# A change to a kernel

A Trainium2 kernel in raw Bass. Each change is traced through the code before it is run; then its result is given, and at the end why.

## The inputs

From the reference program:

~~~python
kernel_name = 'mk_gnn_resnorm_d4_gnn_r64_a272b0'
~~~

The reference program's inputs, by name, type and shape:

~~~text
x: float32 [100000, 48]
src: int32 [50000]
dst: int32 [50000]
edge_attr_48: float32 [50000, 48]
edge_type_8: int32 [50000]
edge_weight: float32 [50000]
edge_weight1: float32 [50000, 1]
L0_gnn_eps: float32 [1]
L2_gnn_weight1: float32 [8, 48, 48]
L2_gnn_weight2: float32 [8, 48, 48]
L2_gnn_bias1: float32 [48]
L2_gnn_bias2: float32 [48]
L3_gnn_theta_w: float32 [48, 48]
L3_gnn_theta_b: float32 [48]
L3_gnn_phi_w: float32 [48, 48]
L3_gnn_phi_b: float32 [48]
~~~

## The kernel

This version passes the check below. Parts that the changes do not touch are left out, as marked.

~~~python
import concourse.bass as bass
from concourse import mybir
from contextlib import ExitStack
F32, I32, F16, BF16 = mybir.dt.float32, mybir.dt.int32, mybir.dt.float16, mybir.dt.bfloat16
ALU, ACT, AX = mybir.AluOpType, mybir.ActivationFunctionType, mybir.AxisListType
N, E, F, R = 100000, 50000, 48, 8
P, T = 128, 4
GE = P * T
U = 4
LU = (4, 4, 2)
NG = -(-E // (GE * U)) * U
NT = NG // U
# ... lines 13 to 16 left out
HP = 125
LINE = N // HP
# ... lines 19 to 22 left out
ROWS = 20
CHUNKS = LINE // ROWS
MAIN = HP // 16 * 16
assert HP * LINE == N and ROWS * CHUNKS == LINE and CHUNKS % U == 0
# ... lines 27 to 29 left out
XL = RS + F
# ... lines 31 to 43 left out
def wait(eng, sem, value):
    if not isinstance(value, int) or value > 0:
        eng.wait_ge(sem, value)
class Chain:
    def __init__(self, eng, sem, per):
        self.eng, self.sem, self.per = eng, sem, per
    def turn(self, n):
        self.base, self.count = n * self.per, 0
        return self
    def then(self, ins):
        ins.then_inc(self.sem, 1)
        self.count += 1
        assert self.count <= self.per
        self.eng.wait_ge(self.sem, self.base + self.count)
    def last(self):
        assert self.count == self.per, (self.count, self.per)
# ... lines 60 to 63 left out
    def sem(self, name):
        self.made.append(self.enter_context(self.nc.semaphore(name)))
        return self.made[-1]
# ... lines 67 to 74 left out
def mid(ap, rows):
    return ap.unsqueeze(2).to_broadcast([ap.shape[0], rows, F])
def gnn(nc, a, out):
    ctx = ExitStack()
    with ctx:
# ... lines 80 to 83 left out
        def sem(name):
            return ctx.enter_context(nc.semaphore(name))
# ... lines 86 to 115 left out
        bias2c = sb("bias2c", [P, F])
# ... lines 117 to 143 left out
        def col(ap, g):
            return ap[:, bass.ds(g * T, T)]
        def rows(table, g, base=0):
            return table[bass.ds(g * GE + base, GE), :].rearrange("(p t) f -> p (t f)", t=T)
        def cells(table, g, base, c0, c1):
            return table[bass.ds(g * GE + base, GE), c0:c1].rearrange("(p t) f -> p t f", t=T)
# ... lines 150 to 176 left out
            def part(work, i, s, k, end=None):
                if (end is not None and k <= end) or (end is None and not begun(i, s, k)):
                    return
                work(*back(i, s, k))
# ... lines 181 to 185 left out
        turns, turns_of, back, begun, part, drained = loops(U)
# ... lines 187 to 200 left out
        def gather(s, table, dst, width, col0=0):
            for t in range(T):
                yield nc.gpsimd.indirect_dma_start(
                    out=dst[s][:, t, 0:width], out_offset=None, in_=table,
                    in_offset=bass.IndirectOffsetOnAxis(ap=ib[s][:, col0 + t:col0 + t + 1], axis=0))
# ... lines 206 to 218 left out
        def put_list(sp, row0, w, base, packed, s_lw, g):
# ... lines 220 to 222 left out
            sp.dma_start(lists[row0:row0 + w, bass.ds(at, GE)], packed[:, :]).then_inc(s_lw, 16)
        early = ctx.enter_context(ExitStack())
        xdst = early.enter_context(nc.sbuf_tensor("xdst", [P, NG * T * F], F32))
        def dst_rows(g):
            return xdst[:, bass.ds(g * (T * F), T * F)].rearrange("p (t f) -> p t f", f=F)
# ... lines 228 to 231 left out
        node_pos = fr("node_pos", [HP, LINE, 2])
# ... lines 233 to 238 left out
        above = fr("above", [HP, HP])
        ends = [fr(f"ends{b}", [NG, GE + GE // 2]) for b in range(2)]
        with ExitStack() as scope:
            def sc(name, shape, dt=F32):
                return scope.enter_context(nc.sbuf_tensor(name, shape, dt))
            dr, dp, dn, kind = (sc(n, [NG, GE], I32) for n in ("dr", "dp", "dn", "kind"))
            at_i, one_i, steps_i = sc("at_i", [NG, GE], I32), sc("one_i", [P, GE], I32), sc("steps_i", [P, LINE], I32)
            dst, nxt, kind_c, ei, whole_i = (sc(n, [P, NC], I32) for n in ("dst", "nxt", "kind_c", "ei", "whole_i"))
            norm_c, t1, over = (sc(n, [P, NC]) for n in ("norm_c", "t1", "over"))
            same, keepr, penr = (sc(n, [NG, GE]) for n in ("same", "keepr", "penr"))
            hot = [sc(f"hot{r}", [NG, GE]) for r in range(R)]
            firsts = [sc(f"firsts{b}", [1, 256]) for b in range(2)]
            carry = sc("carry", [NG, 1])
# ... lines 252 to 259 left out
            with nc.Block() as block:
# ... lines 261 to 315 left out
                def _(dve):
                    dc = Chain(dve, s_chain, 38).turn(0)
# ... lines 318 to 384 left out
                    dc.then(nc.vector.tensor_scalar(bias2c[:, :], bias2[:, :], 0.0, None, ALU.max))
                    dc.then(nc.vector.tensor_reduce(bm[:, :], bias2c[:, :], AX.X, ALU.add))
                    dc.then(nc.vector.tensor_scalar(bm[:, :], bm[:, :], 1.0 / F, None, ALU.mult))
                    dc.then(nc.vector.tensor_scalar(bias2c[:, :], bias2c[:, :], bm[:, :], None, ALU.subtract))
# ... lines 389 to 395 left out
        def fetch_dst(g, done):
            for t in range(T):
                k = g * T + t
                nc.gpsimd.indirect_dma_start(
                    out=xdst[:, k * F:(k + 1) * F], out_offset=None, in_=a["x"],
                    in_offset=bass.IndirectOffsetOnAxis(ap=dstc[:, k:k + 1], axis=0)).then_inc(done, 16)
        with Scope(nc) as scope:
            def sc(name, shape, dt=F32):
                return scope.enter_context(nc.sbuf_tensor(name, shape, dt))
            zeros = sc("zeros", [P, ZW])
            flat_lists = lists.rearrange("k l -> (k l)").rearrange("(q l) -> q l", l=LZ)
            hot_no = [sc(f"hot_no{b}", [P, T, P], F16) for b in range(2)]
            hot_at = [sc(f"hot_at{b}", [P, T, LINE], F16) for b in range(2)]
            marks = [sc(f"marks{b}", [P, T]) for b in range(2)]
            run_end_c = sc("run_end_c", [P, NG * T])
            upto, ones = sc("upto", [HP, LINE]), sc("ones", [HP, HALF])
            below_line = sc("below_line", [HP, 1])
            psC = [bank[b][0:HP, 0:HALF] for b in range(2)]
            psO = bank[2][0:HP, 0:1]
            rest, line_pos, high_pos = sc("rest", [P, NG * T * 5]), sc("line_pos", [HP, LINE]), sc("high_pos", [HP, LINE], BF16)
# ... lines 416 to 419 left out
            with nc.Block() as block:
# ... lines 421 to 465 left out
                def _(pe):
                    def add(i, b, first=False, final=False):
                        pe.wait_ge(s_hots, i * 2 + b + 1)
                        pe.sem_inc(pe_turn, 1)
                        for t in range(T):
                            for h in range(2):
                                last = nc.tensor.matmul(psC[h], hot_no[b][:, t, 0:HP], hot_at[b][:, t, h * HALF:(h + 1) * HALF],
# ... lines 473 to 476 left out
                    with pe.Fori(1, NG // 2 - 1) as i:
                        for b in range(2):
                            add(i, b)
                    add(NG // 2 - 1, 0)
                    add(NG // 2 - 1, 1, final=True)
                    pe.wait_ge(s_upto, 2)
                    nc.tensor.matmul(psO, above[:, :], upto[:, LINE - 1:LINE], start=True, stop=True).then_inc(s_below, 1)
                @block.vector
                def _(dve):
                    fin, term = Chain(dve, s_fin, 4).turn(0), Chain(dve, s_term, 4).turn(0)
                    nc.vector.memset(zeros[:, :], 0.0).then_inc(s_zeros, 1)
                    fin.then(nc.vector.memset(ones[:, :], 1.0))
                    def compare(i, b):
                        g = i * 2 + b
                        wait(dve, s_count, g - 1)
                        nc.vector.tensor_tensor(hot_no[b][:, :, :], steps_h[:, 0:P].unsqueeze(1).to_broadcast([P, T, P]), col(line_no, g).unsqueeze(2).to_broadcast([P, T, P]), ALU.is_equal)
                        dve.wait_ge(s_mark, g + 1)
                        for t in range(T):
                            last = nc.vector.tensor_scalar(hot_at[b][:, t, :], steps_h[:, :], marks[b][:, t:t + 1], None, ALU.is_equal)
                        last.then_inc(s_hots, 1)
                    for i in range(2):
                        for b in range(2):
                            compare(i, b)
                    with dve.Fori(2, NG // 2) as i:
                        for b in range(2):
                            compare(i, b)
                    dve.wait_ge(s_fixed, 1)
                    term.then(nc.vector.tensor_copy(fixed3[:, 0, :], fixed[:, 0:NG * T * 5]))
                    term.then(nc.vector.tensor_tensor(rest[:, :], fixed[:, 0:NG * T * 5], fixed3[:, 0, :], ALU.subtract))
                    term.then(nc.vector.tensor_copy(fixed3[:, 1, :], rest[:, :]))
                    term.then(nc.vector.tensor_tensor(rest[:, :], rest[:, :], fixed3[:, 1, :], ALU.subtract))
                    nc.vector.tensor_copy(fixed3[:, 2, :], rest[:, :])
                    term.last()
                    dve.wait_ge(s_count, NG)
                    nc.vector.tensor_tensor_scan(upto[:, 0:HALF], ones[:, :], psC[0], 0.0, ALU.mult, ALU.add).then_inc(s_upto, 1)
                    dve.wait_ge(s_upto, 1)
                    nc.vector.tensor_tensor_scan(upto[:, HALF:LINE], ones[:, :], psC[1], upto[:, HALF - 1:HALF], ALU.mult, ALU.add).then_inc(s_upto, 1)
                    dve.wait_ge(s_below, 1)
                    dve.wait_ge(s_upto, 2)
                    nc.vector.tensor_copy(below_line[:, :], psO).then_inc(s_upto, 1)
                    dve.wait_ge(s_upto, 3)
                    fin.then(nc.vector.tensor_scalar(upto[:, :], upto[:, :], below_line[:, 0:1], None, ALU.add))
                    for h in range(2):
                        half_line = slice(h * HALF, (h + 1) * HALF)
                        ins = nc.vector.scalar_tensor_tensor(out=line_pos[:, half_line], in0=psC[h], scalar=0.0, in1=upto[:, half_line], op0=ALU.is_gt, op1=ALU.mult)
                    fin.then(ins)
                    fin.then(nc.vector.tensor_copy(high_pos[:, :], line_pos[:, :]))
                    nc.vector.tensor_copy(node_pos[:, :, 0], high_pos[:, :])
                    nc.vector.tensor_tensor(node_pos[:, :, 1], line_pos[:, :], high_pos[:, :], ALU.subtract)
                    fin.last()
        counting.close()
        with Scope(nc) as scope:
            def sc(name, shape, dt=F32):
# ... lines 530 to 541 stand in the diff
            turns_n = CHUNKS // U
            halves = (slice(0, MAIN), slice(MAIN, HP))
            xv = a["x"].rearrange("(p c r) f -> p c (r f)", p=HP, c=CHUNKS)
            tv = node_rows.rearrange("(p c r) w -> p c (r w)", p=HP, c=CHUNKS)
            ov = out.rearrange("(p c r) f -> p c (r f)", p=HP, c=CHUNKS)
            with nc.Block() as block:
                @block.sync
                def _(sp):
                    def store(i, s):
                        n = i * U + s
                        sp.wait_ge(s_x3, n + 1)
                        sp.wait_ge(s_pc, n + 1)
                        for lines in halves:
# ... lines 555 to 574 stand in the diff
                    def load(i, s):
                        n = i * U + s
                        wait(act, s_c1, n - U + 1)
                        wait(act, s_xc, n - U + 1)
                        for lines in halves:
                            act.dma_start(nx[s][lines, :, :].rearrange("p r f -> p (r f)"), xv[lines, bass.ds(n, 1)].rearrange("p c w -> p (c w)")).then_inc(s_nx[s], 16)
                    def keep_x(i, s):
                        act.wait_ge(s_nx[s], 32 * i + 32)
                        wait(act, s_tw[s], 32 * i)
                        nc.scalar.copy(wt[s][:, :, 0:F], nx[s][:, :, :]).then_inc(s_xc, 1)
                    def ends_of(i, s):
                        nc.scalar.copy(wt[s][:, :, NW - 2:NW], node_pos[:, bass.ds((i * U + s) * ROWS, ROWS), :]).then_inc(s_pc, 1)
                    def body(i, s, end=None):
                        part(load, i, s, 0, end)
                        part(keep_x, i, s, 3, end)
                        part(lambda *at: square(*at, s_c1, s_q1), i, s, 3, end)
                        part(lambda *at: root(*at, s_v3, s_s3, nu3, ns3, 1.0 / F), i, s, 4, end)
# ... lines 592 to 597 stand in the diff
                @block.gpsimd
                def _(pool):
                    for g in range(EARLY, NG):
                        fetch_dst(g, s_late)
# ... lines 602 to 620 stand in the diff
                        dve.wait_ge(s_v3, n + 1)
                        ch[6].turn(n)
# ... lines 623 to 629 stand in the diff
                        dve.wait_ge(s_v1, n + 1)
                        ch[3].turn(n)
                        ch[3].then(nc.vector.reciprocal(nr1[:, :], ns1[:, :]))
                        ch[3].then(nc.vector.scalar_tensor_tensor(out=nu2[:, :], in0=nu1[:, :], scalar=c2[0:HP, :], in1=nr1[:, :], op0=ALU.mult, op1=ALU.mult))
                        nc.vector.tensor_tensor(nv2[:, :], nu2[:, :], nr1[:, :], ALU.mult).then_inc(s_v2, 1)
                        ch[3].then(nc.vector.tensor_scalar(nr1[:, :], nr1[:, :], c[0:HP, :], None, ALU.mult))
                    def fourth_of(i, s):
                        n, b = i * U + s, s % 2
# ... lines 638 to 647 stand in the diff
                        dve.wait_ge(s_v2, n + 1)
                        ch[4].turn(n)
# ... lines 650 to 657 stand in the diff
                        part(sum1, i, s, 0, end)
                        part(third, i, s, 1, end)
                        part(second, i, s, 0, end)
                        part(fourth_of, i, s, 1, end)
                        part(second_rows, i, s, 0, end)
                    drained(dve, body, 1, turns_n)
        front.close()
        with Scope(nc) as scope:
            def st(name, w, n=2):
                return slots(name, [P, T, w], n=n, scope=scope)
            gb, efb = st("gb", NW, U), st("efb", F, U)
            msg, act0, tb = st("msg0_", F), st("act0_", MW), st("tb", PW, U)
            rec = slots("rec", [P, K3, T, 6], BF16, scope=scope)
            chosen = slots("chosen", [P, T, GE], BF16, n=2, scope=scope)
            packed = slots("packed", [6, GE], n=2, scope=scope)
            fl = slots("fl", [P, T], scope=scope)
            base = slots("base", [1, 1], I32, n=U, scope=scope)
            ey, ed, eq = (scope.enter_context(nc.sbuf_tensor(n, [P, T, F], F32)) for n in ("ey", "ed", "eq"))
            wl, em, eu, er, es, place = (
                scope.enter_context(nc.sbuf_tensor(n, [P, T], F32)) for n in ("wl", "em", "eu", "er", "es", "place"))
            psT, psR, psC = bank[0:2], [wide(z, MW) for z in bank[2:4]], bank[4:6]
            s_g = [sem(f"a_g{s}") for s in range(U)]
            s_ef, s_kb = ([scope.sem(f"a_{n}{s}") for s in range(U)] for n in ("ef", "kb"))
            s_tbw = [scope.sem(f"a_tbw{s}") for s in range(U)]
            s_lsw, s_fw = ([scope.sem(f"a_{n}{s}") for s in range(U)] for n in ("lsw", "fw"))
            (s_stage, s_add, s_fl, s_relu, s_m1, s_cols, s_scan, s_rows, s_sum, s_cr, s_rec, s_hot, s_pack, s_packed, s_lw,
             s_tb, s_weight, s_epi, s_evar, s_estd, s_kt) = (scope.sem(f"a_{n}") for n in (
                 "stage", "add", "fl", "relu", "m1", "cols", "scan", "rows", "sum", "cr", "rec", "hot", "pack", "packed",
                 "lw", "tb", "weight", "epi", "evar", "estd", "kt"))
            s_zero, s_centred = scope.sem("a_zero"), scope.sem("a_centred")
            with nc.Block() as block:
                @block.sync
                def _(sp):
                    for s in range(U):
                        sp.dma_start(kb[s][PW:MW, :], a["keep_tail"]).then_inc(s_kt, 16)
                    def load(i, s):
                        g = i * U + s
                        wait(sp, s_add, g - U + 1)
                        sp.dma_start(flat(efb[s]), a["edge"][:, bass.ds(g * T * F, T * F)]).then_inc(s_ef[s], 16)
                        wait(sp, s_scan, g - U + 1)
                        sp.dma_start(kb[s][0:2 * F, :], edge_keep[0:1, bass.ds(g * GE, GE)].to_broadcast([2 * F, GE])).then_inc(s_kb[s], 16)
                        sp.dma_start(kb[s][2 * F:PW, :], edge_keep[0:1, bass.ds(g * GE, GE)]).then_inc(s_kb[s], 16)
                    def store(i, s):
                        g, b = i * U + s, s % 2
                        sp.wait_ge(s_fl, g + 1)
                        sp.dma_start(onehot[R:R + 1, bass.ds(g * GE, GE)].rearrange("o (p t) -> (o p) t", t=T), fl[s][:, :]).then_inc(s_fw[s], 16)
                        sp.wait_ge(s_tb, g + 1)
                        sp.dma_start(cells(upper_rows, g, 1, 0, PW), tb[s][:, :, :]).then_inc(s_tbw[s], 16)
                    def store_list(i, s):
                        g = i * U + s
                        sp.wait_ge(s_packed, g + 1)
                        put_list(sp, 0, 6, base[s], packed[s % 2], s_lw, g)
                    def body(i, s, end=None):
# ... lines 711 to 720 left out
                def _(act):
# ... lines 722 to 725 left out
                    def root(s_in, n, s_done, to, of, scale):
                        act.wait_ge(s_in, n + 1)
                        nc.scalar.activation(to[:, :], of[:, :], ACT.Sqrt, bias=lneps[:, :], scale=scale).then_inc(s_done, 1)
                    def record(i, s):
# ... lines 730 to 735 left out
                        nc.scalar.copy(rec[s][:, :, :, 1:6], fixed3[:, :, bass.ds(g * T * 5, T * 5)].rearrange("p k (t w) -> p k t w", w=5)).then_inc(s_rec, 1)
# ... lines 737 to 749 left out
                    def relued(i, s):
# ... lines 751 to 756 left out
                        nc.scalar.copy(act0[b][:, :, 2 * F:MW], fl[s][:, :].unsqueeze(2).to_broadcast([P, T, 3])).then_inc(s_relu, 1)
                        record(i, s)
                    def run_squares(i, s):
                        act.wait_ge(s_centred, i * U + s + 1)
                        for t in range(T):
                            last = nc.scalar.activation(eq[:, t, :], ed[:, t, :], ACT.Square, accum_out=eu[:, t:t + 1])
# ... lines 763 to 815 left out
                def _(dve):
                    weight, epi = Chain(dve, s_weight, 1), Chain(dve, s_epi, 3)
# ... lines 818 to 820 left out
                    def run_end(i, s):
# ... lines 822 to 826 left out
                        epi.then(nc.vector.tensor_reduce(em[:, :], ey[:, :, :], AX.X, ALU.add))
                        nc.vector.scalar_tensor_tensor(out=ed[:, :, :], in0=mid(em[:, :], T), scalar=-1.0 / F, in1=ey[:, :, :], op0=ALU.mult, op1=ALU.add).then_inc(s_centred, 1)
                    def run_end_x1(i, s):
# ... lines 830 to 838 left out
                        epi.then(nc.vector.reciprocal(er[:, :], es[:, :]))
                        nc.vector.tensor_tensor(tb[s][:, :, 0:F], ed[:, :, :], mid(er[:, :], T), ALU.mult).then_inc(s_tb, 1)
                        epi.last()
                    def body(i, s):
# ... lines 843 to 852 left out
                        nc.vector.tensor_tensor(act0[b][:, :, F:2 * F], gb[s][:, :, F:2 * F], mid(wl[:, :], T), ALU.mult).then_inc(s_m1, 1)
# ... lines 854 to 908 left out
        def run_lines(dve, made):
            now, before, after = made[0][0:3]
            (ends, firsts, places, carry), (s_places, s_chain, s_line, s_first, s_carry, s_out) = run_tiles, run_marks
            dc = Chain(dve, s_chain, 16).turn(0)
# ... lines 913 to 997 left out
        def second_stage(scope, tag, lo, turns_n, psH, carried):
# ... lines 999 to 1021 left out
            s_o = [sem(f"{tag}o{s}") for s in range(U)]
            (s_ones, s_cols, s_xT, s_h, s_h1, s_m, s_mw, s_scan2, s_scan3, s_rows, s_rc, s_d, s_dT, s_th,
             s_x2, s_x3, s_xo, s_y4, s_own) = (se(n) for n in (
# ... lines 1025 to 1027 left out
            def sync_part(sp):
                def load(i, s):
# ... lines 1030 to 1036 left out
                    sp.dma_start(xT[s][XB:RK, :], onehot[:, bass.ds(o * GE, GE)]).then_inc(s_oh[s], 16)
                    wait(sp, s_mw, g - U + 1)
                    sp.dma_start(nb[s][:, :], a["norm_row"][bass.ds(o * GE, GE)].partition_broadcast(F)).then_inc(s_nb[s], 16)
                    wait(sp, s_scan2, g - U + 1)
                    sp.dma_start(kb[s][0:F, :], edge_keep[0:1, bass.ds(o * GE, GE)].to_broadcast([F, GE])).then_inc(s_kb[s], 16)
                    wait(sp, s_scan3, g - U + 1)
                    sp.dma_start(kp[s][RS:XL, :], edge_keep[1:2, bass.ds(o * GE, GE)].to_broadcast([F, GE])).then_inc(s_kp[s], 16)
# ... lines 1044 to 1051 left out
                def store_x3(i, s):
                    sp.wait_ge(s_x3, i * U + s + 1)
# ... lines 1054 to 1059 left out
                def finish():
                    for s in range(U):
                        for done in (s_x2w, s_rtw, s_x3w):
                            sp.wait_ge(done[s], 16 * turns_n)
                sp.wait_ge(s_ones, 1)
                return body, finish
            def scalar_part(act):
                def square(k, i, s):
# ... lines 1068 to 1070 left out
                    nc.scalar.activation(q[:, :, :], d[:, :, :], ACT.Square).then_inc(s_sq[k], 1)
                def root(k, i, s):
                    m, u, r, std = few[k]
                    act.wait_ge(s_var[k], i * U + s + 1)
                    nc.scalar.activation(std[:, :], u[:, :], ACT.Sqrt, bias=(eps100 if k == 2 else lneps)[:, :], scale=1.0 / F).then_inc(s_std[k], 1)
# ... lines 1076 to 1111 left out
            def pool_part(pool, after):
                bound = pool.to_reg(N - 1)
                def scatter(i, s):
                    pool.wait_ge(s_xo, i * U + s + 1)
                    pool.sem_inc(pool_turn, 1)
                    for t in range(T):
                        nc.gpsimd.indirect_dma_start(
                            out=out, out_offset=bass.IndirectOffsetOnAxis(ap=ob[s][:, t:t + 1], axis=0),
                            in_=xo[s][:, t, :], in_offset=None, bounds_check=bound, oob_is_err=False).then_inc(s_o[s], 16)
                def body(i, s, end=None):
                    part(scatter, i, s, after, end)
                def finish():
                    for s in range(U):
                        pool.wait_ge(s_o[s], turns_n * 16 * T)
                return body, finish
            def tensor_part(pe):
# ... lines 1128 to 1143 left out
                def cols_d(i, s):
                    g = i * U + s
                    pe.wait_ge(s_x3, g + 1)
# ... lines 1147 to 1166 left out
                def sums(i, s):
# ... lines 1168 to 1172 left out
                    for t in range(T):
                        last = nc.tensor.matmul(psR[:, t, 0:XL], slot(sc[b], t), mixer[:, :], start=True, stop=True)
# ... lines 1175 to 1185 left out
            def vector_part(dve):
                ln = {k: Chain(dve, s_ln[k], n) for k, n in ((2, 1), (3, 3), (4, 2))}
                if not carried:
                    for b in range(2):
                        nc.vector.memset(sc[b][32:RS, :], 1.0)
# ... lines 1191 to 1193 left out
                def center(k):
                    y, d, q = big[k]
                    m, u, r, std = few[k]
                    ln[k].then(nc.vector.tensor_reduce(m[:, :], y[:, :, :], AX.X, ALU.add))
                    nc.vector.scalar_tensor_tensor(out=d[:, :, :], in0=mid(m[:, :], T), scalar=-1.0 / F, in1=y[:, :, :], op0=ALU.mult, op1=ALU.add).then_inc(s_cen[k], 1)
                def spread_of(k, i, s):
# ... lines 1200 to 1202 left out
                    nc.vector.tensor_reduce(u[:, :], q[:, :, :], AX.X, ALU.add).then_inc(s_var[k], 1)
                def scaled(k, i, s, to):
# ... lines 1205 to 1208 left out
                    ln[k].then(nc.vector.reciprocal(r[:, :], std[:, :]))
                    return nc.vector.tensor_tensor(to, d[:, :, :], mid(r[:, :], T), ALU.mult)
# ... lines 1211 to 1225 left out
                def add_up(i, s):
# ... lines 1227 to 1231 left out
                    start = 0.0 if not carried and not begun(i, s, 1) else sc[1 - b][0:F, GE - 1:GE]
                    nc.vector.tensor_tensor_scan(sc[b][0:F, :], kb[s][0:F, :], mw[b][:, :], start, ALU.mult, ALU.add).then_inc(s_scan2, 1)
                def highest(i, s):
# ... lines 1235 to 1239 left out
                    start = 0.0 if not carried and not begun(i, s, 1) else sc[1 - b][RS:XL, GE - 1:GE]
                    nc.vector.tensor_tensor_scan(sc[b][RS:XL, :], kp[s][RS:XL, :], psM[RS:XL, :], start, ALU.add, ALU.max).then_inc(s_scan3, 1)
# ... lines 1242 to 1248 left out
                def norm3_end(i, s):
# ... lines 1250 to 1252 left out
                    scaled(3, i, s, x3d[s][:, :, :]).then_inc(s_x3, 1)
# ... lines 1254 to 1260 left out
                def norm4_end(i, s):
                    g = i * U + s
                    wait(dve, s_o[s], i * 16 * T)
# ... lines 1264 to 1285 left out
        def drain(body, turns_n, depth):
            for j in range(depth):
                body(turns_n + j // U, j % U, j)
        sc = slots("sc", [XL, GE], n=2)
# ... lines 1290 to 1355 left out
        def level(k, table):
# ... lines 1357 to 1362 left out
            with Scope(nc) as scope:
# ... lines 1364 to 1374 left out
                ds = st("ds", F, U) if k == 1 else None
# ... lines 1376 to 1382 left out
                s_g, s_o = ([sem(f"l{k}_{n}{s}") for s in range(U)] for n in ("g", "o"))
                s_ltw, s_yw = se("ltw", 2), se("yw", 2)
                (s_stage, s_msg, s_cols, s_scan, s_rows, s_cr, s_rec, s_hot, s_pack, s_packed, s_lw, s_lt, s_y0, s_ds, s_pl) = (se(n) for n in ("stage", "msg", "cols", "scan", "rows", "cr", "rec", "hot", "pack", "packed", "lw",
                                          "lt", "y0", "ds", "pl"))
                with nc.Block() as block:
                    @block.sync
                    def _(sp):
                        n = turns_of(sp, k)
                        def load(i, s):
# ... lines 1392 to 1394 left out
                            sp.dma_start(lc[s][:, :, :], lists[row0:row0 + held_rows, bass.ds(g * GE + 1, GE)].rearrange("r (p t) -> p r t", t=T)).then_inc(s_lc[s], 16)
                        def load_keep(i, s):
# ... lines 1397 to 1399 left out
                            sp.dma_start(kb[s][0:2 * F, :], list_keep[k][0:1, bass.ds(g * GE, GE)].to_broadcast([2 * F, GE])).then_inc(s_kb[s], 16)
                            if k < 2:
                                sp.dma_start(kb[s][2 * F:PW, :], list_keep[k][0:1, bass.ds(g * GE, GE)]).then_inc(s_kb[s], 16)
# ... lines 1403 to 1442 left out
                    def _(act):
# ... lines 1444 to 1450 left out
                        def record(i, s):
                            g, b = i * U + s, s % 2
                            act.wait_ge(s_g[s], (i + 1) * 16 * gathers)
                            if k < 2:
                                wait(act, s_pack, g - U + 1)
                                if k == 1:
                                    wait(act, s_o[s], i * 16 * T)
# ... lines 1458 to 1494 left out
                    def _(pool):
# ... lines 1496 to 1505 left out
                        def scatter(i, s):
# ... lines 1507 to 1510 left out
                            for t in range(T):
                                nc.gpsimd.indirect_dma_start(
                                    out=deep_sum[0], out_offset=bass.IndirectOffsetOnAxis(ap=ob[s][:, t:t + 1], axis=0),
                                    in_=ds[s][:, t, :], in_offset=None, bounds_check=bound, oob_is_err=False).then_inc(s_o[s], 16)
# ... lines 1515 to 1519 left out
                        if k == 1:
                            for s in range(U):
                                pool.wait_ge(s_o[s], n * 16 * T)
# ... lines 1523 to 1551 left out
                    def _(dve):
                        n = turns_of(dve, k)
                        def message(i, s):
# ... lines 1555 to 1557 left out
                            if k < 2:
                                nc.vector.tensor_scalar(msg[b][:, :, 2 * F:MW], gp[s][:, :, 2 * F:PW].to_broadcast([P, T, 3]), 0.0, None, ALU.is_gt)
# ... lines 1560 to 1565 left out
                            nc.vector.tensor_tensor(msg[b][:, :, 0:2 * F], gp[s][:, :, 0:2 * F], lc[s][:, 2, :].unsqueeze(2).to_broadcast([P, T, 2 * F]), ALU.mult).then_inc(s_msg, 1)
                        def run_end(i, s):
# ... lines 1568 to 1572 left out
                            if k < 2:
# ... lines 1574 to 1577 left out
                                if k == 1:
                                    wait(dve, s_o[s], i * 16 * T)
                                    nc.vector.tensor_tensor(ds[s][:, :, :], lt[b][:, :, 0:F], lt[b][:, :, F:2 * F], ALU.add).then_inc(s_ds, 1)
# ... lines 1581 to 1604 left out
        def steps():
            C = LU[2]
# ... lines 1607 to 1620 left out
            with Scope(nc) as scope:
                def st(name, n=2):
                    return slots(name, [P, T, F], n=n, scope=scope)
                gb, rbuf, msg, ds, ad = st("ugb"), st("urb"), st("umsg"), st("uds"), st("uad")
# ... lines 1625 to 1632 left out
                s_g, s_o = ([sem(f"u_{n}{s}") for s in range(C)] for n in ("g", "o"))
# ... lines 1634 to 1638 left out
                with nc.Block() as block:
# ... lines 1640 to 1651 left out
                    def _(act):
# ... lines 1653 to 1655 left out
                        def one(k, source, target, mode):
# ... lines 1657 to 1659 left out
                            def load(i, s):
                                g = i * C + s
                                wait(act, s_scan, k * m + g - 1)
                                act.dma_start(kl[s][:, :], list_keep[2][0:1, bass.ds(g * GE, GE)].to_broadcast([F, GE])).then_inc(s_kl[s], 16)
# ... lines 1664 to 1676 left out
                            def number(i, s):
                                wait(act, s_o[s], i * 16 * T)
# ... lines 1679 to 1707 left out
                    def _(pool):
# ... lines 1709 to 1712 left out
                        def one(k, source, target, mode):
# ... lines 1714 to 1720 left out
                            def scatter(i, s):
# ... lines 1722 to 1725 left out
                                for t in range(T):
                                    nc.gpsimd.indirect_dma_start(
                                        out=deep_sum[1], out_offset=bass.IndirectOffsetOnAxis(ap=ob[s][:, t:t + 1], axis=0),
                                        in_=ds[s][:, t, :], in_offset=None, bounds_check=bound, oob_is_err=False).then_inc(s_o[s], 16)
# ... lines 1730 to 1751 left out
                        for s in range(C):
                            pool.wait_ge(s_o[s], n * 16 * T)
# ... lines 1754 to 1792 left out
                    def _(dve):
# ... lines 1794 to 1801 left out
                        def one(k, source, target, mode):
                            def message(i, s):
# ... lines 1804 to 1806 left out
                                nc.vector.tensor_tensor(msg[s][:, :, :], gb[s][:, :, :], mid(col(w_2, i * C + s), T), ALU.mult).then_inc(s_msg, 1)
                            def epilogue(i, s):
# ... lines 1809 to 1811 left out
                                if mode == "end":
                                    wait(dve, s_o[s], i * 16 * T)
                                    nc.vector.tensor_tensor(ds[s][:, :, :], psR[:, :, :], ad[s][:, :, :], ALU.add).then_inc(s_pre, 1)
                                    dve.wait_ge(s_pre, i * C + s + 1)
                                    nc.vector.tensor_tensor(ds[s][:, :, :], ds[s][:, :, :], ae[s][:, :, :], ALU.add).then_inc(s_acc, 1)
# ... lines 1817 to 1858 left out
        def xd(g):
            return XD[:, bass.ds(g * (T * F), T * F)].rearrange("p (t f) -> p t f", f=F)
        def last_norm(dve, epi, big, few, s_var, s_std, g):
            (y, d, q), (m, u, r, std) = big, few
            epi.then(nc.vector.tensor_reduce(m[:, :], y[:, :, :], AX.X, ALU.add))
            epi.then(nc.vector.scalar_tensor_tensor(out=d[:, :, :], in0=mid(m[:, :], T), scalar=-1.0 / F, in1=y[:, :, :], op0=ALU.mult, op1=ALU.add))
            epi.then(nc.vector.tensor_tensor(q[:, :, :], d[:, :, :], d[:, :, :], ALU.mult))
            nc.vector.tensor_reduce(u[:, :], q[:, :, :], AX.X, ALU.add).then_inc(s_var, 1)
            dve.wait_ge(s_std, g + 1)
            epi.then(nc.vector.reciprocal(r[:, :], std[:, :]))
# ... lines 1869 to 1871 left out
        with Scope(nc) as scope:
# ... lines 1873 to 1882 left out
                scope.sem(f"m_{n}") for n in ("add", "sum", "sq", "var", "std", "xd", "ln"))
            with nc.Block() as block:
                @block.sync
                def _(sp):
# ... lines 1887 to 1893 left out
                    def store(i, s):
                        g = i * U + s
                        sp.wait_ge(s_xd, g + 1)
                        sp.dma_start(rows(layer[2], g, 1), XD[:, bass.ds(g * T * F, T * F)]).then_inc(s_st[s % 2], 16)
# ... lines 1898 to 1912 left out
                def _(act):
                    n = turns_of(act, 0)
                    def square(i, s):
                        act.wait_ge(s_sum, i * U + s + 1)
                        nc.scalar.activation(square_of[s][:, :, :], total[s][:, :, :], ACT.Square).then_inc(s_sq, 1)
                    def root(i, s):
                        u, r, std = few[s]
                        act.wait_ge(s_var, i * U + s + 1)
                        nc.scalar.activation(std[:, :], u[:, :], ACT.Sqrt, bias=eps100[:, :], scale=1.0 / F).then_inc(s_std, 1)
# ... lines 1922 to 1945 left out
                def _(dve):
                    n = turns_of(dve, 0)
                    ln = Chain(dve, s_ln, 1)
# ... lines 1949 to 1958 left out
                    def square_sum(i, s):
                        dve.wait_ge(s_sq, i * U + s + 1)
                        nc.vector.tensor_reduce(few[s][0][:, :], square_of[s][:, :, :], AX.X, ALU.add).then_inc(s_var, 1)
                    def scaled(i, s):
# ... lines 1963 to 1966 left out
                        ln.then(nc.vector.reciprocal(r[:, :], std[:, :]))
                        nc.vector.tensor_tensor(xd(g), total[s][:, :, :], mid(r[:, :], T), ALU.mult).then_inc(s_xd, 1)
# ... lines 1969 to 1973 left out
        with Scope(nc) as scope:
# ... lines 1975 to 1984 left out
            s_x3 = [scope.sem(f"c_x3{b}") for b in range(2)]
# ... lines 1986 to 1988 left out
            with nc.Block() as block:
                @block.sync
                def _(sp):
                    n = turns_of(sp, 0)
                    sp.wait_ge(s_gap, 1)
                    def load(i, s):
                        g = i * U + s
                        wait(sp, s_h, RC * (g - U + 1))
                        sp.dma_start(xT[s][XB:XB + R, :], onehot_list[:, bass.ds(g * GE, GE)]).then_inc(s_oh[s], 16)
                        wait(sp, s_mw, g - U + 1)
                        sp.dma_start(nb[s][:, :], lists[4:5, bass.ds(g * GE + 1, GE)].to_broadcast([F, GE])).then_inc(s_nb[s], 16)
                        wait(sp, s_scan, g - U + 1)
                        sp.dma_start(kb[s][0:F, :], list_keep[0][0:1, bass.ds(g * GE, GE)].to_broadcast([F, GE])).then_inc(s_kb[s], 16)
                        wait(sp, s_sum, g - U + 1)
                        sp.dma_start(sg[s][:, :, :], cells(held, g, 0, 0, F)).then_inc(s_sg[s], 16)
                    def store(i, s):
                        g = i * U + s
                        sp.wait_ge(s_xd, g + 1)
                        sp.dma_start(rows(layer[3], g, 1), XD[:, bass.ds(g * T * F, T * F)]).then_inc(s_x3[s % 2], 16)
# ... lines 2008 to 2011 left out
                    for b in range(2):
                        sp.wait_ge(s_x3[b], 32 * n)
                    sp.sem_inc(sp_turn, 1)
                @block.scalar
                def _(act):
# ... lines 2017 to 2029 left out
                    def root(i, s):
                        m, u, r, std = few
                        act.wait_ge(s_var, i * U + s + 1)
                        nc.scalar.activation(std[:, :], u[:, :], ACT.Sqrt, bias=lneps[:, :], scale=1.0 / F).then_inc(s_std, 1)
# ... lines 2034 to 2091 left out
                def _(dve):
                    n = turns_of(dve, 0)
                    epi = Chain(dve, s_epi, 5)
# ... lines 2095 to 2098 left out
                    def epilogue(i, s):
# ... lines 2100 to 2108 left out
                        nc.vector.tensor_tensor(xd(g), big[1][:, :, :], mid(few[2][:, :], T), ALU.mult).then_inc(s_xd, 1)
# ... lines 2110 to 2129 left out
        with Scope(nc) as scope:
# ... lines 2131 to 2139 left out
            s_g, s_o = ([sem(f"d_{n}{s}") for s in range(U)] for n in ("g", "o"))
# ... lines 2141 to 2143 left out
            with nc.Block() as block:
                @block.sync
                def _(sp):
                    n = turns_of(sp, 0)
                    def load(i, s):
                        g = i * U + s
                        wait(sp, s_scan, g - U + 1)
                        sp.dma_start(kb[s][0:F, :], list_keep[0][1:2, bass.ds(g * GE, GE)].to_broadcast([F, GE])).then_inc(s_kb[s], 16)
                        wait(sp, s_obs, g - U + 1)
                        sp.dma_start(lc[s][:, :], lists[6:7, bass.ds(g * GE + 1, GE)].rearrange("o (p t) -> (o p) t", t=T)).then_inc(s_lc[s], 16)
# ... lines 2154 to 2158 left out
                def _(act):
# ... lines 2160 to 2163 left out
                    def root(i, s):
                        m, u, r, std = few
                        act.wait_ge(s_var, i * U + s + 1)
                        nc.scalar.activation(std[:, :], u[:, :], ACT.Sqrt, bias=lneps[:, :], scale=1.0 / F).then_inc(s_std, 1)
# ... lines 2168 to 2179 left out
                    def number(i, s):
                        act.wait_ge(s_lc[s], (i + 1) * 16)
                        wait(act, s_o[s], i * 16 * T)
# ... lines 2183 to 2195 left out
                def _(pool):
# ... lines 2197 to 2205 left out
                    def scatter(i, s):
# ... lines 2207 to 2210 left out
                        for t in range(T):
                            nc.gpsimd.indirect_dma_start(
                                out=out, out_offset=bass.IndirectOffsetOnAxis(ap=ob[s][:, t:t + 1], axis=0),
                                in_=xo[s][:, t, :], in_offset=None, bounds_check=bound, oob_is_err=False).then_inc(s_o[s], 16)
# ... lines 2215 to 2218 left out
                    for s in range(U):
                        pool.wait_ge(s_o[s], n * 16 * T)
# ... lines 2221 to 2256 left out
                def _(dve):
                    n = turns_of(dve, 0)
                    epi = Chain(dve, s_epi, 5)
# ... lines 2260 to 2262 left out
                    def epilogue(i, s):
# ... lines 2264 to 2272 left out
                        wait(dve, s_o[s], i * 16 * T)
                        nc.vector.tensor_tensor(xo[s][:, :, :], big[1][:, :, :], mid(few[2][:, :], T), ALU.mult).then_inc(s_xo, 1)
# ... lines 2275 to 2287 left out
def kernel(**inputs):
# ... lines 2289 to 2297 left out
    arrays = {
# ... lines 2299 to 2320 left out
        "above": np.triu(np.ones((HP, HP), np.float32), 1),
# ... lines 2322 to 2330 left out
~~~

## The check

Each version is built for the chip and then run in the instruction-level simulator with its race detector on. The run must end, and the outputs must be finite and agree with the reference within bounds. A version can fail by a data race, a semaphore race, a deadlock, NaN or inf, wrong values, a read of memory that it has not written, or a refusal by the build. The simulator fills memory that was never written with NaN and refuses most reads of bytes that still belong to an earlier tile.

## Change 1, to the kernel above

~~~diff
--- before.py
+++ after.py
@@ -530,12 +530,14 @@
                 return scope.enter_context(nc.sbuf_tensor(name, shape, dt))
             wt = [sc(f"wt{s}", [HP, ROWS, NW]) for s in range(U)]
             nx = [sc(f"nx{s}", [HP, ROWS, F]) for s in range(U)]
-            no, nd, nq = ([sc(f"{n}{b}", [HP, ROWS, F]) for b in range(2)] for n in ("no", "nd", "nq"))
-            nm, ns1, ns2, ns3, ns4, nr1, nr2, nr3, nr4, nu1, nu2, nv2, nu3, nu4, nv4 = (
-                sc(n, [HP, ROWS]) for n in ("nm", "ns1", "ns2", "ns3", "ns4", "nr1", "nr2", "nr3", "nr4", "nu1", "nu2", "nv2",
+            no, nq = sc("no", [HP, ROWS, F]), sc("nq", [HP, ROWS, F])
+            nd = [sc(f"nd{s}", [HP, ROWS, F]) for s in range(U)]
+            nr4 = [sc(f"nr4{b}", [HP, ROWS]) for b in range(2)]
+            nm, ns1, ns2, ns3, ns4, nr1, nr2, nr3, nu1, nu2, nv2, nu3, nu4, nv4 = (
+                sc(n, [HP, ROWS]) for n in ("nm", "ns1", "ns2", "ns3", "ns4", "nr1", "nr2", "nr3", "nu1", "nu2", "nv2",
                                             "nu3", "nu4", "nv4"))
             s_nx, s_tw = ([scope.sem(f"n_{n}{s}") for s in range(U)] for n in ("nx", "tw"))
-            s_ow = [scope.sem(f"n_ow{b}") for b in range(2)]
+            s_ow, s_r4 = scope.sem("n_ow"), scope.sem("n_r4")
             (s_c1, s_c2, s_q1, s_q2, s_v1, s_v2, s_v3, s_v4, s_s1, s_s2, s_s3, s_s4, s_x3, s_o, s_pc, s_xc, s_a1, s_a3, s_a4, s_a6, s_a7) = (
                 scope.sem(f"n_{n}") for n in ("c1", "c2", "q1", "q2", "v1", "v2", "v3", "v4", "s1", "s2", "s3", "s4", "x3", "o",
                                               "pc", "xc", "a1", "a3", "a4", "a6", "a7"))
@@ -555,20 +557,26 @@
                             sp.dma_start(tv[lines, bass.ds(n, 1)].rearrange("p c w -> p (c w)"), wt[s][lines, :, :].rearrange("p r w -> p (r w)")).then_inc(s_tw[s], 16)
                         sp.wait_ge(s_o, n + 1)
                         for lines in halves:
-                            sp.dma_start(ov[lines, bass.ds(n, 1)].rearrange("p c w -> p (c w)"), no[s % 2][lines, :, :].rearrange("p r f -> p (r f)")).then_inc(s_ow[s % 2], 16)
+                            sp.dma_start(ov[lines, bass.ds(n, 1)].rearrange("p c w -> p (c w)"), no[lines, :, :].rearrange("p r f -> p (r f)")).then_inc(s_ow, 16)
                     def body(i, s, end=None):
                         part(store, i, s, 1, end)
                     drained(sp, body, 1, turns_n)
                     for s in range(U):
                         sp.wait_ge(s_tw[s], 32 * turns_n)
-                    for b in range(2):
-                        sp.wait_ge(s_ow[b], 64 * turns_n)
+                    sp.wait_ge(s_ow, 32 * CHUNKS)
                 @block.scalar
                 def _(act):
                     def square(i, s, s_in, s_done):
                         b = s % 2
                         act.wait_ge(s_in, i * U + s + 1)
-                        nc.scalar.activation(nq[b][:, :, :], nd[b][:, :, :], ACT.Square).then_inc(s_done, 1)
+                        nc.scalar.activation(nq[:, :, :], nd[s][:, :, :], ACT.Square).then_inc(s_done, 1)
+                    def rows_out(i, s):
+                        n, b = i * U + s, s % 2
+                        act.wait_ge(s_r4, n + 1)
+                        wait(act, s_ow, 32 * n)
+                        for r in range(ROWS):
+                            last = nc.scalar.activation(no[:, r, :], nd[s][:, r, :], ACT.Identity, scale=nr4[b][:, r:r + 1])
+                        last.then_inc(s_o, 1)
                     def root(i, s, s_in, s_done, of, to, scale, eps=lneps):
                         act.wait_ge(s_in, i * U + s + 1)
                         nc.scalar.activation(to[:, :], of[:, :], ACT.Sqrt, bias=eps[0:HP, :], scale=scale).then_inc(s_done, 1)
@@ -592,6 +600,7 @@
                         part(lambda *at: root(*at, s_v1, s_s1, nu1, ns1, c2[0:HP, :]), i, s, 3, end)
                         part(lambda *at: root(*at, s_v4, s_s4, nv4, ns4, 1.0 / F), i, s, 4, end)
                         part(lambda *at: root(*at, s_v2, s_s2, nv2, ns2, 1.0, eps_keep), i, s, 3, end)
+                        part(rows_out, i, s, 4, end)
                         part(ends_of, i, s, 3, end)
                         part(lambda *at: square(*at, s_c2, s_q2), i, s, 3, end)
                     drained(act, body, 4, turns_n)
@@ -602,19 +611,20 @@
                     pool.wait_ge(s_late, NG * 16 * T)
                 @block.vector
                 def _(dve):
-                    ch = {k: Chain(dve, z, n) for k, z, n in ((1, s_a1, 1), (3, s_a3, 3), (4, s_a4, 3), (6, s_a6, 2), (7, s_a7, 2))}
+                    ch = {k: Chain(dve, z, n) for k, z, n in ((1, s_a1, 1), (3, s_a3, 3), (4, s_a4, 3), (6, s_a6, 2), (7, s_a7, 1))}
                     def center(i, s):
                         n, b = i * U + s, s % 2
                         dve.wait_ge(s_nx[s], 32 * i + 32)
+                        wait(dve, s_o, n - U + 1)
                         ch[1].turn(n)
                         ch[1].then(nc.vector.tensor_reduce(nm[:, :], nx[s][:, :, :], AX.X, ALU.add))
-                        nc.vector.scalar_tensor_tensor(out=nd[b][:, :, :], in0=mid(nm[:, :], ROWS), scalar=-1.0 / F, in1=nx[s][:, :, :], op0=ALU.mult, op1=ALU.add).then_inc(s_c1, 1)
+                        nc.vector.scalar_tensor_tensor(out=nd[s][:, :, :], in0=mid(nm[:, :], ROWS), scalar=-1.0 / F, in1=nx[s][:, :, :], op0=ALU.mult, op1=ALU.add).then_inc(s_c1, 1)
                     def sum3(i, s):
                         dve.wait_ge(s_q2, i * U + s + 1)
-                        nc.vector.tensor_reduce(nu3[:, :], nq[s % 2][:, :, :], AX.X, ALU.add).then_inc(s_v3, 1)
+                        nc.vector.tensor_reduce(nu3[:, :], nq[:, :, :], AX.X, ALU.add).then_inc(s_v3, 1)
                     def sum1(i, s):
                         dve.wait_ge(s_q1, i * U + s + 1)
-                        nc.vector.tensor_reduce(nu1[:, :], nq[s % 2][:, :, :], AX.X, ALU.add).then_inc(s_v1, 1)
+                        nc.vector.tensor_reduce(nu1[:, :], nq[:, :, :], AX.X, ALU.add).then_inc(s_v1, 1)
                     def third(i, s):
                         n, b = i * U + s, s % 2
                         dve.wait_ge(s_s3, n + 1)
@@ -623,7 +633,7 @@
                         ch[6].then(nc.vector.reciprocal(nr3[:, :], ns3[:, :]))
                         ch[6].then(nc.vector.tensor_tensor(nu4[:, :], nu3[:, :], nr3[:, :], ALU.mult))
                         nc.vector.tensor_tensor(nv4[:, :], nu4[:, :], nr3[:, :], ALU.mult).then_inc(s_v4, 1)
-                        nc.vector.tensor_tensor(wt[s][:, :, 2 * F:3 * F], nd[b][:, :, :], mid(nr3[:, :], ROWS), ALU.mult).then_inc(s_x3, 1)
+                        nc.vector.tensor_tensor(wt[s][:, :, 2 * F:3 * F], nd[s][:, :, :], mid(nr3[:, :], ROWS), ALU.mult).then_inc(s_x3, 1)
                     def second(i, s):
                         n = i * U + s
                         dve.wait_ge(s_s1, n + 1)
@@ -638,10 +648,9 @@
                         dve.wait_ge(s_s4, n + 1)
                         dve.wait_ge(s_v4, n + 1)
                         ch[7].turn(n)
-                        ch[7].then(nc.vector.reciprocal(nr4[:, :], ns4[:, :]))
-                        ch[7].then(nc.vector.tensor_tensor(nr4[:, :], nr4[:, :], nr3[:, :], ALU.mult))
-                        wait(dve, s_ow[b], 32 * (i * 2 + s // 2))
-                        nc.vector.tensor_tensor(no[b][:, :, :], nd[b][:, :, :], mid(nr4[:, :], ROWS), ALU.mult).then_inc(s_o, 1)
+                        wait(dve, s_o, n - 1)
+                        ch[7].then(nc.vector.reciprocal(nr4[b][:, :], ns4[:, :]))
+                        nc.vector.tensor_tensor(nr4[b][:, :], nr4[b][:, :], nr3[:, :], ALU.mult).then_inc(s_r4, 1)
                     def second_rows(i, s):
                         n, b = i * U + s, s % 2
                         dve.wait_ge(s_s2, n + 1)
@@ -650,8 +659,8 @@
                         ch[4].then(nc.vector.reciprocal(nr2[:, :], ns2[:, :]))
                         nc.vector.scalar_tensor_tensor(out=wt[s][:, :, NW - 3], in0=node_pos[:, bass.ds(n * ROWS, ROWS), 0], scalar=0.0, in1=ns2[:, :], op0=ALU.is_equal, op1=ALU.mult)
                         ch[4].then(nc.vector.tensor_tensor(nr2[:, :], nr2[:, :], nr1[:, :], ALU.mult))
-                        ch[4].then(nc.vector.tensor_tensor(wt[s][:, :, F:2 * F], nd[b][:, :, :], mid(nr2[:, :], ROWS), ALU.mult))
-                        nc.vector.tensor_tensor(nd[b][:, :, :], wt[s][:, :, F:2 * F], bias2c[0:HP, :].unsqueeze(1).to_broadcast([HP, ROWS, F]), ALU.add).then_inc(s_c2, 1)
+                        ch[4].then(nc.vector.tensor_tensor(wt[s][:, :, F:2 * F], nd[s][:, :, :], mid(nr2[:, :], ROWS), ALU.mult))
+                        nc.vector.tensor_tensor(nd[s][:, :, :], wt[s][:, :, F:2 * F], bias2c[0:HP, :].unsqueeze(1).to_broadcast([HP, ROWS, F]), ALU.add).then_inc(s_c2, 1)
                     def body(i, s, end=None):
                         part(center, i, s, 0, end)
                         part(sum3, i, s, 1, end)
~~~

### Trace

1. Hunks in order.
 - Allocation: `no` and `nq` drop from two buffers to one, `nd` grows from two to `U` = 4, `nr4` from one to two. `s_ow` becomes one semaphore and `s_r4` is new.
 - Sync engine: the store reads `no` and increments `s_ow`; the final wait is `32 * CHUNKS`.
 - Scalar engine: `square` writes the single `nq` from `nd[s]`. New `rows_out` does 20 `ACT.Identity` activations into `no`, with waits on `s_r4` and `s_ow`.
 - Scalar body: `rows_out` is placed at depth 4, between the root on `s_v2` and `ends_of`.
 - Vector engine: chain 7 has one step. `center` waits on `s_o` and writes `nd[s]`. `sum3` and `sum1` read the single `nq`.
 - Vector engine: `third` and `second_rows` use `nd[s]`. `fourth_of` writes `nr4[b]` and increments `s_r4`; its multiply into `no` is gone.

2. Sizes. One `[125, 20, 48]` F32 buffer is 3840 bytes per partition. `nd` adds two, while `no` and `nq` remove one each, so the net is zero; `nr4` adds 80 bytes. The semaphore count is unchanged (two `s_ow` became `s_ow` and `s_r4`). Nothing here strains space.

3. Chain 7. `ch[7].turn(n)` sets base n with per 1, and one `then` is called. The reciprocal raises `s_a7` to n+1 and is awaited before the multiply reads `nr4[b]`. The counts agree.

4. Is `nr4[b]` overwritten while `rows_out` still reads it? `fourth_of(n)` runs `wait(dve, s_o, n - 1)`. For n = 2 it needs `s_o` >= 1, so `rows_out(0)`, the former user of buffer 0, is done. For n = 39 it needs 38, so chunk 37 is done. `s_o` is attached only to the 20th activation, on a strict-FIFO engine. `rows_out(n)` waits `s_r4` >= n+1 before it reads. This reuse is ordered.

5. Is `nd[s]` reused too early? `center(n)` runs `wait(dve, s_o, n - U + 1)`; at n = 4 that is 1, so `rows_out(0)` has finished reading `nd[0]`. `square` on `s_c2` for chunk 0 precedes it on the scalar queue, and the vector reads of chunk 0 come before the multiply of `fourth_of(0)`, whose `s_r4` count `rows_out(0)` waits for. At n = 39 the wait is 36, which covers chunk 35. Ordered.

6. Is `no` safe as one buffer? `rows_out(n)` waits `s_ow` >= 32n, which is every store of chunks 0 to n-1 at full count. The two stores of chunk n are issued only after `s_o` >= n+1, so no later DMA can fill that count early. The last total is 32 * 40 = 1280, equal to `32 * CHUNKS`. Ordered.

7. Could the new waits form a cycle? In scalar order, the root on `s_v4` for chunk n comes first, then the root on `s_v2` for n+1, then `rows_out(n)`. In vector order, `third(n)` gives `s_v4`, `second(n+1)` gives `s_v2`, `fourth_of(n)` gives `s_r4`, and then `second_rows(n+1)` runs. `rows_out(n)` needs `fourth_of(n)`, which needs only `s_s4` for n and `s_o` >= n-1. The store of n-1 needs `s_x3`, `s_pc` and `s_o` for n-1, all earlier. `center(n+1)` needs only `rows_out(n-3)`. No cycle appears.

8. Operands of `rows_out`. Input and output are SBUF `[125, 48]`, and the scale is a `[125, 1]` pointer operand. The Trainium skill's ScalarE page states that ACTIVATE computes func(scale * in + bias) and takes such a scale. Value: nd times 1/s4 times 1/s3, the same product as before.

9. The single `nq`. Each chunk uses it twice: `square` on `s_c1` then `sum1`, and `square` on `s_c2` then `sum3`. Within one chunk, `square` on `s_c2` waits for `second_rows(n)`, which follows `sum1(n)` and waits `s_v1` through `second(n)`. That half is ordered.

10. Across chunks: can `square` on `s_c1` for chunk n+1 write `nq` while `sum3(n)` has yet to read it? The vector body for turn n+1 is `center(n+1)`, `sum3(n)`, `sum1(n+1)`, and so on. So `s_c1` reaches n+2 before `sum3(n)` is even issued. The scalar body finishes chunk n with `square` on `s_c2`, which raises `s_q2` to n+1, then goes to `load`, `keep_x(n+1)` and `square` on `s_c1` for n+1.

11. With numbers for chunk 0: `square(s_c2)` raises `s_q2` to 1. `sum3(0)` may then start reading `nq`. On the scalar queue, `keep_x(1)` waits only `s_nx[1]` >= 32 and no `s_tw` at i = 0. Then `square` waits `s_c1` >= 2, satisfied by `center(1)`, and overwrites `nq`. The wait on `s_v3` >= 1 sits in `root` at depth 4, listed after that square. Nothing earlier on the scalar queue observes `sum3(0)`.

12. Does another wait close it in later trips? For chunk 20 against `sum3(19)`: `load` waits on old `s_c1` and `s_xc`; `keep_x(20)` has i = 5, s = 0 and waits `s_tw[0]` >= 160, that is, chunk 16's store. None implies `s_v3` >= 20. The last pair, 38 and 39, is the same. Formerly the parity index sent the two accesses to different buffers; with one buffer the write and the read overlap in address. `keep_x` only delays the write and does not order it.

13. Weighing: the buffers `nd`, `nr4` and `no` are guarded. The scalar write of `nq` for chunk n+1 and the vector read in `sum3(n)` have no ordering edge on any trip from the first pair on. Wrong sums could follow from it, but the race detector is expected to report the unordered pair first. The forecast is a data race on `nq`.

Verdict before the run: it fails with a data race (chance of passing: 4 in 100).

### Result

The version failed with a data race.

~~~text
RaceCondition: Single-core race (core 0)
WRITE(nq) without proper synchronization with prior op READ(nq) which is DVE instruction #605, but this WRITE is only synchronized with DVE instructions through #604.
Prior Instruction I-2620 : DVE TensorReduce wait:S[n_q2]>=1 out=[dt.float32@nu3_set:[[20, 125], [1, 20]]] in=[dt.float32@nq_set:[[960, 125], [48, 20], [1, 48]]] op=AluOpType.add axis=AxisListType.X  update:S[n_v3]++1
Current Instruction I-1191 : ACT Activation wait:S[n_c1]>=2 out=[dt.float32@nq_set:[[960, 125], [1, 960]]] in=[dt.float32@nd1_set:[[960, 125], [1, 960]], 0, 1, 0] func=ActivationFunctionType.Square  update:S[n_q1]++1
~~~

## Trying a fix

Step 11 found this: the WRITE, I-1191, is chunk 1's `s_c1` square; the READ, I-2620 (DVE #605), is `sum3(0)`; `n_c1` at 2 covers only #604. Scalar must observe `s_v3` before that square. The root already waits for it, so moving the root ahead keeps one `nq`.

~~~diff
--- before.py
+++ after.py
@@ -596,6 +596,6 @@
                         part(load, i, s, 0, end)
                         part(keep_x, i, s, 3, end)
+                        part(lambda *at: root(*at, s_v3, s_s3, nu3, ns3, 1.0 / F), i, s, 4, end)
                         part(lambda *at: square(*at, s_c1, s_q1), i, s, 3, end)
-                        part(lambda *at: root(*at, s_v3, s_s3, nu3, ns3, 1.0 / F), i, s, 4, end)
                         part(lambda *at: root(*at, s_v1, s_s1, nu1, ns1, c2[0:HP, :]), i, s, 3, end)
                         part(lambda *at: root(*at, s_v4, s_s4, nv4, ns4, 1.0 / F), i, s, 4, end)
~~~

Before chunk n's first square, the root waits for `s_v3` >= n, so `sum3(n-1)` has read `nq`. That sum needs `s_q2` from the previous scalar turn and `center(n)`, whose load was issued earlier, so no cycle arises. Counts and space stay the same. `ns3` and `nr3` reuse still passes through the next `s_v3`. The remaining risk is a fault elsewhere in the new `rows_out` path that this race hid. Chance of passing: 90 in 100.

The patched version passed the check.

The pass confirms the cause, and that the moved wait adds no deadlock or race in the simulator; the patched version was not run on a chip. The patch cures the fault with one `nq` kept. It gives up the overlap of `sum3(n-1)` with chunk n's first square, and puts one root ahead of that square. The second square needs no mend: `second(n)` already waits for `sum1(n)`. The new `rows_out` path passed too. That a part at depth 4 works on the chunk before that of a part at depth 3 rests on `back`, which is among the left-out lines.

## Why change 1 failed

The deciding rule is that a semaphore count covers only what is ordered before that increment: a count from ahead of a read says nothing about the read. Before the change the `s % 2` index parted the neighbouring chunks, and by chunk n+2's square the scalar engine had already waited `s_v3` >= n+1 in `root`. The Trainium skill's overview calls unsynchronized concurrent access to the same memory a real hazard between engines, so a chip is exposed to wrong sums; not run there.

The trace in hindsight. The forecast was right, and steps 10 and 11 decided it. Step 7 is false in "needs only `s_s4` for n and `s_o` >= n-1": `fourth_of` also waits `s_v4` >= n+1. It is also false in "`center(n+1)` needs only `rows_out(n-3)`": it also waits `s_nx[s]`. Step 10 overstates "before `sum3(n)` is even issued": `center(n+1)` is queued first, but its count can arrive after `sum3(n)` has been issued. Step 12's last pair rests on the left-out `drained`. The failing run settles the first pair only and left the absence of a cycle open; the patched version, which keeps the change's other waits, ran to its end.

To carry over. When a double buffer is reduced to one, take each consumer on the other engine and find the wait, direct or through other waits, that orders it before the next write. A wait placed later in the same turn, here `s_v3` behind the square, protected two buffers but not one.
